# A change to a kernel

A Trainium2 kernel in Tile. Each change is traced through the code before it is run; then its result is given, and at the end why.

## The inputs

From the reference program:

~~~python
kernel_name = 'mk_gnn_resnorm_d2_gnn_r8_4030f5'
~~~

The reference program's inputs, by name, type and shape:

~~~text
x: float32 [12500, 32]
src: int32 [400000]
dst: int32 [400000]
edge_attr_16: float32 [400000, 16]
edge_attr_3: float32 [400000, 3]
L0_gnn_g1: float32 [32, 160]
L0_gnn_mu1: float32 [5, 3]
L0_gnn_sigma1: float32 [5, 3]
L0_gnn_root1: float32 [32, 32]
L0_gnn_b1: float32 [32]
L0_gnn_gam1: float32 [32]
L0_gnn_bet1: float32 [32]
L0_gnn_g2: float32 [32, 160]
L0_gnn_mu2: float32 [5, 3]
L0_gnn_sigma2: float32 [5, 3]
L0_gnn_root2: float32 [32, 32]
L0_gnn_b2: float32 [32]
L0_gnn_gam2: float32 [32]
L0_gnn_bet2: float32 [32]
L0_gnn_gs: float32 [32, 32]
L0_gnn_mus: float32 [1, 3]
L0_gnn_sigmas: float32 [1, 3]
L0_gnn_roots: float32 [32, 32]
L0_gnn_bs: float32 [32]
L0_gnn_gams: float32 [32]
L0_gnn_bets: float32 [32]
L1_gnn_Wf1: float32 [80, 64]
L1_gnn_bf1: float32 [64]
L1_gnn_Wf2: float32 [64, 64]
L1_gnn_bf2: float32 [64]
L1_gnn_Wn1: float32 [64, 64]
L1_gnn_bn1: float32 [64]
L1_gnn_Wn2: float32 [64, 32]
L1_gnn_bn2: float32 [32]
~~~

## The kernel

This version passes the check below. Parts that the changes do not touch are left out, as marked.

~~~python
from contextlib import ExitStack
import concourse.bass as bass
import concourse.tile as tile
from concourse import mybir
from concourse.bass import ds
from concourse.masks import make_identity
from concourse._compat import with_exitstack
F32 = mybir.dt.float32
F16 = mybir.dt.float16
F8 = mybir.dt.float8e4
I32 = mybir.dt.int32
AF = mybir.ActivationFunctionType
ALU = mybir.AluOpType
AX = mybir.AxisListType
ET = mybir.EngineType
PSUM = bass.MemoryType.PSUM
P = 128
NN = 12500
NE = 400000
NT = 98
NP = NT * P
NWIN = NP + P
NCOL = NE // P
NCH = 105
JC = 30
CB = [c * NCOL // NCH for c in range(NCH + 1)]
NG = 49
BB = [0, 1] + list(range(5, NCH + 1, 5))
NB = len(BB) - 1
BW = 5 * JC
MC = 7
NM = NCH // MC
SL = NG * P
PAY = 77
# ... lines 35 to 40 stand in the diff
DONE = object()
def run(*gens):
    gens = [g for g in gens if g is not None]
    while gens:
        gens = [g for g in gens if next(g, DONE) is not DONE]
def batch_of(c):
    b = max(k for k in range(NB) if BB[k] <= c)
    return b, (c - BB[b]) * JC
def few(gen, n, after=0):
    for _ in range(after):
        yield
    for _ in range(n):
        if next(gen, DONE) is DONE:
            return
        yield
@with_exitstack
def gnn_kernel(ctx: ExitStack, tc: tile.TileContext, I, out, dbg=None):
    nc = tc.nc
    dbg = dbg or {}
    nch = dbg.get("nch", NCH)
    cp = ctx.enter_context(tc.tile_pool(name="cp", bufs=1))
    def ctile(shape, dt, name, pool=None):
        return (pool or cp).tile(shape, dt, tag=name, name=name)
    scr = [nc.dram_tensor(f"scr{c}", (SL, PAY), F32).ap() for c in range(NCH)]
    sld = [nc.dram_tensor(f"sld{c}", (SL,), F16).ap() for c in range(NCH)]
    bcd = [nc.dram_tensor(f"bcd{m}", (NG, MC, P), F16).ap() for m in range(NM)]
    hot = [nc.dram_tensor(f"hot{m}", (7, P, MC, 3, 7, P), F8).ap() for m in range(NM)]
    y1d = nc.dram_tensor("y1d", (NWIN, 65), F32).ap()
    y2d = nc.dram_tensor("y2d", (NWIN, 32), F32).ap()
    hdd = nc.dram_tensor("hdd", (NWIN, 64), F32).ap()
    hsd = nc.dram_tensor("hsd", (NWIN, 65), F32).ap()
    d1d = nc.dram_tensor("d1d", (P, NT, 65), F32).ap()
    s1d = nc.dram_tensor("s1d", (NWIN, 193), F32).ap()
    s2d = nc.dram_tensor("s2d", (NWIN, 160), F32).ap()
    hd1 = nc.dram_tensor("hd1", (NP, 32), F32).ap()
    r1d = nc.dram_tensor("r1d", (P, NT, 65), F32).ap()
    x1d = nc.dram_tensor("x1d", (NWIN, 64), F16).ap()
    ident = ctile([P, P], F32, "ident")
    make_identity(nc, ident)
    ident16 = ctile([P, P], F16, "ident16")
    nc.vector.tensor_copy(ident16, ident)
    tri = ctile([P, P], F16, "tri")
    nc.gpsimd.memset(tri, 1.0)
    nc.gpsimd.affine_select(out=tri, in_=tri, compare_op=ALU.is_gt, fill=0.0, base=0,
                            pattern=[[1, P]], channel_multiplier=-1)
    iota_h = ctile([P, 256], F16, "iota_h")
    nc.gpsimd.iota(iota_h, pattern=[[1, 256]], base=1, channel_multiplier=0, allow_small_or_imprecise_dtypes=True)
    iota_p = ctile([P, 2], F32, "iota_p")
    nc.gpsimd.iota(iota_p, pattern=[[P, 2]], base=1, channel_multiplier=1, allow_small_or_imprecise_dtypes=True)
    pm = ctile([P, 1], F32, "pm")
    nc.vector.tensor_single_scalar(pm, iota_p[:, 0:1], NN - (NT - 1) * P + 0.5, op=ALU.is_lt)
    ones_r = ctile([1, P], F32, "ones_r")
    ones_m = ctile([P, P], F32, "ones_m")
    zt = ctile([P, 7 * PAY], F32, "zt")
    mmax = ctile([P, JC], F32, "mmax")
# ... lines 96 to 112 left out
    def zero_table(d):
        run(zero_parts(d))
# ... lines 115 to 153 left out
    class Conv:
# ... lines 155 to 171 left out
        def rows(self, c):
# ... lines 173 to 183 left out
            yield from self.load_sb(c)
        def last_rows(self, c):
            self.load_blk(c)
            yield
            yield from self.rows(c)
# ... lines 189 to 332 left out
    def first_conv(qp, bp, wp, pp):
# ... lines 334 to 385 left out
        def roots():
# ... lines 387 to 390 left out
            for g in range(26):
                if g < 25:
                    nt = min(4, NT - 4 * g)
                    k = 32 * nt
                    tp = pp.tile([P, P], F32, tag="misc", name=f"rt{g}", bufs=2)
                    nc.tensor.transpose(tp[:k, :], xt[:, 4 * g:4 * g + nt, :].rearrange("p t f -> p (t f)"), ident)
                    tss[g] = wp.tile([P, P], F32, tag=("ny", "nz")[g % 2], name=f"rts{g}", bufs=1)
                    nc.scalar.copy(tss[g][:k, :], tp[:k, :])
                if g > 0:
                    o = 4 * g - 4
                    nt = min(4, NT - o)
                    k = 32 * nt
                    ts = tss.pop(g - 1)
                    po = pp.tile([P, 4, 64], F32, tag="misc", name=f"ro{g}", bufs=2)
                    nc.tensor.matmul(po[:, :nt, :], ts[:k, :], wbd[:k, :nt, :], start=True, stop=True)
                    rs = ros[g % 2]
                    nc.vector.tensor_add(rs[:, :nt, 0:64], po[:, :nt, :],
                                         brow[:, None, :].to_broadcast([P, nt, 64]))
                    nc.sync.dma_start(r1d[:, o:o + nt, :], rs[:, :nt, :])
                yield
        def batch(b):
# ... lines 412 to 447 left out
            def squares(k):
                r = []
                for d in range(3):
                    i = 3 * k + d
                    sq = wp.tile([P, BW], F32, tag="sq", name=f"sq{b}_{i}", bufs=5)[:, :w]
                    nc.scalar.activation(sq, e3[:, d, :], AF.Square, bias=nmu[:, i:i + 1])
                    r.append(sq)
# ... lines 455 to 553 left out
        with tc.manual_schedule(engines={ET.PE, ET.DVE, ET.Activation, ET.SP}):
# ... lines 555 to 563 left out
            next(first)
            load_e16(0)
            run(zero_scr(0), load_wc())
# ... lines 567 to 574 left out
            next(first)
            next(first)
            run(place(0), first)
            wg = rg = xg = zg = iter(())
            us = cv.units()
            early = {ready(b) + 3: b for b in range(NBT - 1) if ready(b) < nch}
            for i in range(-2, nch + 3):
# ... lines 582 to 589 left out
                if i == -1:
                    run(xg)
# ... lines 592 to 600 left out
                run(xg if i == -2 else None,
# ... lines 602 to 611 left out
                    few(first_block(wp, pp, 2, early[i]), 10, 1) if i in early else None,
# ... lines 613 to 616 left out
                if i == 0:
                    for b in range(NBT - 1):
                        if ready(b) < nch:
                            late(ready(b), BT * P * (b + 1))
                    c = (nch - 1) // MC * MC
                    if done_blocks(c):
                        late(c, done_blocks(c) * Update.BT * P)
                if i == nch - 1:
                    unfit(wp, pp)
            for b in range(len(early), NBT):
                run(first_block(wp, pp, 2, b))
# ... lines 628 to 636 left out
    def tiles(b):
        return slice(BT * b, BT * b + BT)
# ... lines 639 to 648 left out
    def ready(b):
        return -(-BT * P * (b + 1) * NCH // NN) + 1
    def done_blocks(c):
        return min(6, NN * c // NCH // (Update.BT * P))
    class Norm:
# ... lines 654 to 659 left out
        def sums(self, pp, z, tag, bufs, name):
            k = 448 // self.n
            t = pp.tile([P, k, self.n], F32, tag=tag, name=self.name + name, bufs=bufs)
            for o in range(0, BT, k):
                nc.tensor.matmul(t, ones_m, z[:, o:o + k, :], start=o == 0, stop=o + k == BT)
# ... lines 665 to 670 left out
        def block(self, wp, pp, tag, bufs, b, z, sq):
            if b == 0:
# ... lines 673 to 675 left out
                nc.vector.tensor_scalar_mul(self.piv, self.piv, 1.0 / (BT * P))
            nc.vector.tensor_sub(z, z, self.piv[:, None, :].to_broadcast([P, BT, self.n]))
            if b == NBT - 1:
                nc.vector.tensor_scalar_mul(z[:, BT - 1, :], z[:, BT - 1, :], pm)
            nc.scalar.activation(sq, z, AF.Square)
            yield
            ts = [self.sums(pp, v, tag, bufs, f"{b}_{q}") for q, v in enumerate((z, sq))]
# ... lines 683 to 696 left out
            nc.vector.tensor_sub(self.of, bet, t)
    def first_block(wp, pp, bufs, b):
        t = tiles(b)
        z = wp.tile([P, BT, 65], F32, tag="nz", name=f"nz{b}", bufs=1)
        nc.sync.dma_start(z, r1d[:, t, :])
        y = wp.tile([P, BT, 65], F32, tag="ny", name=f"ny{b}", bufs=1)
        nc.sync.dma_start(y, nodes(y1d)[:, t, :])
        yield
        yield
        nc.vector.tensor_copy(cnt[:, t], y[:, :, 64])
        nc.vector.tensor_scalar_max(rc[:, t], cnt[:, t], 1.0)
        nc.vector.reciprocal(rc[:, t], rc[:, t])
        nc.vector.tensor_mul(y[:, :, 0:64], y[:, :, 0:64], rc[:, t, None].to_broadcast([P, BT, 64]))
        nc.vector.tensor_add(z[:, :, 0:64], z[:, :, 0:64], y[:, :, 0:64])
        yield
        yield from nm1.block(wp, pp, "misc", bufs, b, z[:, :, 0:64], y[:, :, 0:64])
        nc.sync.dma_start(d1d[:, t, :], z)
        yield
    def second_block(wp, pp, bufs, b, r2):
        t = tiles(b)
        y = wp.tile([P, BT, 32], F32, tag="ny", name=f"nw{b}", bufs=1)
        nc.sync.dma_start(y, nodes(y2d)[:, t, :])
        yield
        yield
        nc.vector.tensor_mul(y, y, rc[:, t, None].to_broadcast([P, BT, 32]))
        nc.vector.tensor_add(r2[:, t, :], r2[:, t, :], y)
        yield
        yield from nm2.block(wp, pp, "misc", bufs, b, r2[:, t, :], y)
    def second_roots(wp, pp, bufs, r2):
        for g in range(25):
            nt = min(4, NT - 4 * g)
            k, t = 32 * nt, slice(4 * g, 4 * g + nt)
            tp = pp.tile([P, P], F32, tag="misc", name=f"la{g}", bufs=bufs)
            nc.tensor.transpose(tp[:k, :], r2[:, t, :].rearrange("p t f -> p (t f)"), ident)
            yield
            ts = wp.tile([P, P], F32, tag="lts", name=f"lb{g}")
            nc.scalar.copy(ts[:k, :], tp[:k, :])
            yield
            po = pp.tile([P, 4, 32], F32, tag="misc", name=f"lo{g}", bufs=bufs)
            nc.tensor.matmul(po[:, :nt, :], ts[:k, :], rw2[:k, :nt, :], start=True, stop=True)
            yield
            nc.scalar.copy(r2[:, t, :], po[:, :nt, :])
            nc.gpsimd.tensor_add(r2[:, t, :], r2[:, t, :], b2b[:, None, :].to_broadcast([P, nt, 32]))
            yield
    def elu(pool, t, res, tag, bufs, name):
        p = pool.tile([P, BT, 32], F32, tag=tag, name=name + "p", bufs=bufs)
        n = pool.tile([P, BT, 32], F32, tag=tag, name=name + "n", bufs=bufs)
        nc.scalar.activation(n, t, AF.Relu, scale=-1.0)
        nc.scalar.activation(n, n, AF.Exp, scale=-1.0)
        nc.scalar.activation(p, t, AF.Relu)
        nc.vector.scalar_tensor_tensor(res, n, -1.0, p, op0=ALU.add, op1=ALU.add)
    def layer_norm(pool, z, tag, bufs, name):
        nt = z.shape[1]
        sh = [P, nt, 32]
# ... lines 751 to 763 stand in the diff
            t = tiles(b)
            sh = [P, BT, 32]
            v = wp.tile(sh, F32, tag="nv", name=f"hv{b}")
            nc.vector.tensor_mul(v, hs[:, t, 0:32], nm1.sc[:, None, 0:32].to_broadcast(sh))
            nc.vector.tensor_add(v, v, nm1.of[:, None, 0:32].to_broadcast(sh))
            elu(wp, v, r2[:, t, :], "ne", 4, f"h{b}")
            nc.scalar.copy(htab[:, t, 0:32], r2[:, t, :])
            nc.gpsimd.tensor_sub(htab[:, t, 32:64], r2[:, t, :], htab[:, t, 0:32])
            nc.sync.dma_start(nodes(hd1)[:, t, :], r2[:, t, :])
            yield
    def shortcut():
        for b in range(NBT):
            t = tiles(b)
            sh = [P, BT, 32]
            nc.gpsimd.tensor_mul(hs[:, t, 32:64], hs[:, t, 32:64], nm1.sc[:, None, 32:64].to_broadcast(sh))
            yield
            nc.gpsimd.tensor_add(hs[:, t, 32:64], hs[:, t, 32:64], nm1.of[:, None, 32:64].to_broadcast(sh))
            yield
    def second_conv(wp, pp, htab):
        cv = Conv(wp, pp, htab, 5, 6, False, gt2, 80, 2, y2d, False, 1, 2)
        with tc.manual_schedule(engines={ET.PE, ET.DVE, ET.Activation, ET.SP, ET.Pool}):
            nc.sync.dma_start(hs[:, tiles(0), :], d1d[:, tiles(0), :])
            cv.load_hot(0)
            cv.load_blk(0)
            nc.sync.dma_start(hs[:, tiles(1), :], d1d[:, tiles(1), :])
            for g in range(1, HL):
                cv.load_hot(g)
            for b in range(2, NBT):
                nc.sync.dma_start(hs[:, tiles(b), :], d1d[:, tiles(b), :])
            if nch > 1:
                cv.load_blk(1)
            fn = first_norm(wp, htab)
            run(few(fn, 2))
            us, lp, sp = cv.units(), second_roots(wp, pp, 3, r2), shortcut()
            early = {ready(b) + 3: b for b in range(NBT - 1) if ready(b) < nch}
            for c in range(nch + 3):
                run(few(us, 7),
                    fn if c == 0 else None,
                    cv.tail(c - 2) if 0 <= c - 2 < nch else None,
                    few(lp, max(2, 100 // max(1, nch - 1) + 1), 5) if c > 0 else None,
                    few(sp, 14 // max(1, nch - 1) + 1, 5) if c > 0 else None,
                    few(second_block(wp, pp, 3, early[c], r2), 9, 1) if c in early else None)
                if c == 0:
                    nc.sync.dma_start(x1, nodes(I["x"]))
                if c + 2 < nch:
                    cv.load_blk(c + 2)
                if 0 <= c - 3 < nch:
                    cv.put(c - 3)
            run(lp, sp)
            for b in range(len(early), NBT):
                run(second_block(wp, pp, 3, b, r2))
            nm2.scale(wp, gam2, bet2)
    def second_norm(wp, pp):
        sh = [P, BT, 32]
        for b in range(NBT):
            t = tiles(b)
            nc.gpsimd.tensor_add(hs[:, t, 32:64], hs[:, t, 32:64], nm2.of[:, None, :].to_broadcast(sh))
            v = wp.tile(sh, F32, tag="es", name=f"xv{b}", bufs=3)
            nc.vector.tensor_mul(v, r2[:, t, :], nm2.sc[:, None, :].to_broadcast(sh))
# ... lines 823 to 829 stand in the diff
            if "x1" in dbg:
                nc.sync.dma_start(nodes(dbg["x1"])[:, t, :], x1[:, t, :])
            nc.gpsimd.tensor_add(x1[:, t, :], x1[:, t, :], bn2[:, None, :].to_broadcast(sh))
    def flow(wp, pp, mp2):
        nm = (nch + MC - 1) // MC
        NU = NG * nm
        blks, bcs, wins, hots, dhs, ess, xss, tvs, vals, pds, pss, psrs, hds, blts, sps = ({} for _ in range(15))
        his = [ctile([P, MC, 129], F16, f"hi{k}", wp) for k in range(3)]
        for h in his:
            nc.vector.memset(h[:, :, 128:129], 1.0)
        wf = wp.tile([P, 2, 2, 64], F32, tag="t", name="wf", bufs=3)
        for k in range(2):
            for q in range(4):
                for h in range(2):
                    r = 32 if ((q < 2) == (k == 0)) == (h == 0) else 0
                    nc.sync.dma_start(wf[32 * q:32 * q + 32, k, h, :], I["Wf1"][r:r + 32, :])
        wfs = ctile([P, 2, 2, P], F16, "wfs", wp)
        load_bn2()
        load_update_weights()
        wv = wf.rearrange("p k h f -> p k (h f)")
        nc.vector.tensor_copy(wfs[:, 0], wv)
        nc.vector.tensor_sub(wfs[:, 1], wv, wfs[:, 0])
        def load_blk(g):
            m, s = divmod(g, NG)
            n = 4 if s % 7 == 0 else 3
            t = wp.tile([P, MC, 4, PAY], F32, tag="blk", name=f"fb{g}", bufs=3)
            blts[g] = (t, n)
            for k in range(n):
                blks[g + k] = t[:, :, k, :]
            for i in range(MC):
                nc.sync.dma_start(t[:, i, 0:n], scr[m * MC + i].rearrange("(r s) w -> r s w", s=NG)[:, s:s + n, :])
                yield
        def load_hot(g):
            m, u = divmod(g // 7, 7)
            if g // 7 % 3 < 2:
                t = wp.tile([P, MC, 3, 7, P], F8, tag="hot", name=f"fh{g}")
            else:
                t = mp2.tile([P, MC, 3, 7, P], F8, tag="r2", name=f"fh{g}")
            for k in range(7):
                hots[g + k] = t[:, :, :, k, :]
            for i in range(MC):
                nc.sync.dma_start(t[:, i], hot[m][u][:, i])
                yield
        def load_bc(g):
            m, s = divmod(g, NG)
            bcs[g] = wp.tile([P, MC, P], F16, tag="bc", name=f"fc{g}", bufs=5)
            nc.sync.dma_start(bcs[g], bcd[m][s].rearrange("c r -> (c r)").partition_broadcast(P))
        def load_win(m, i):
            if i == 0:
                wins[m] = wp.tile([P, MC, 64], F16, tag="win", name=f"fw{m}")
            nc.sync.dma_start(wins[m][:, i, :], x1d[ds(base_reg(m * MC + i, ET.SP), P), :])
        def node_hots(g):
            dhs[g] = wp.tile([P, MC, P], F16, tag="dt", name=f"fd{g}", bufs=3)
            nc.vector.tensor_scalar(dhs[g], bcs.pop(g), iota_p[:, 0:1], None, op0=ALU.is_equal)
        def edge_hots(g):
# ... lines 885 to 927 left out
                    for l in range(2):
                        nc.tensor.matmul(v, xs[:, i, :], wfs[:, l, i // 4, :], start=(l == 0), stop=(l == 1))
                nc.vector.tensor_tensor(t[:, i0:i1], pr[:, :n], blk[:, i0:i1, None, 0:64].to_broadcast([P, n, 2, 64]),
                                        op=ALU.add)
            tv = t.rearrange("p c h f -> p c (h f)")
            nc.scalar.activation(tv, tv, AF.Relu)
            tvs[g] = tv
        def split(g):
            tv, hi = tvs.pop(g), his[g % 3]
            nc.scalar.copy(hi[:, 0:MC - 1, 0:128], tv[:, 0:MC - 1])
            yield
            nc.vector.tensor_copy(hi[:, MC - 1, 0:128], tv[:, MC - 1])
            lo = wp.tile([P, MC, P], F16, tag="lo", name=f"lo{g}", bufs=3)
            nc.gpsimd.tensor_sub(lo, tv, hi[:, :, 0:128])
            vals[g] = (hi, lo)
            yield
        def sums(g):
            m, s = divmod(g, NG)
            (hi, lo), es, ht = vals.pop(g), ess.pop(g), hots.pop(g)
            if s == 0:
                pds[m] = pp.tile([P, MC, 64], F32, tag="pd", name=f"pd{m}", bufs=1)
            pd = pds[m]
            psr = pss[g] = pp.tile([P, 2, 65], F32, tag="psr", name=f"psr{g}", bufs=2)
            for i in range(MC):
                nc.tensor.matmul(pd[:, i, :], ht[:, i, 2, :], hi[:, i, 0:64], start=(s == 0 and i == 0), stop=False,
                                 skip_group_check=True)
                nc.tensor.matmul(pd[:, i, :], ht[:, i, 2, :], lo[:, i, 0:64], start=False, stop=(s == NG - 1),
                                 skip_group_check=True)
                for h in range(2):
                    nc.tensor.matmul(psr[:, h, :], es[:, i, 128 * h:128 * h + 128], hi[:, i, 64:129],
                                     start=(i == 0 and h == 0), stop=False, skip_group_check=True)
                    nc.tensor.matmul(psr[:, h, 0:64], es[:, i, 128 * h:128 * h + 128], lo[:, i, 64:128],
                                     start=False, stop=(i == MC - 1), skip_group_check=True)
            blks.pop(g)
        def pack(g):
            m, s = divmod(g, NG)
            pk = wp.tile([P, 2, 65], F32, tag="pk", name=f"pk{g}")
            nc.scalar.copy(pk, pss.pop(g))
            psrs[g] = pk
            if s == NG - 1:
                hd = wp.tile([P, MC, 64], F32, tag="hd", name=f"hd{m}")
                nc.scalar.copy(hd, pds.pop(m))
                hds[m] = hd
        def keep(g):
            s = g % NG
            v = hs[:, 2 * s:2 * s + 2, :]
            if g < NG:
                nc.gpsimd.tensor_copy(v, psrs.pop(g))
            else:
                nc.gpsimd.tensor_add(v, v, psrs.pop(g))
        with tc.manual_schedule(engines={ET.PE, ET.DVE, ET.Activation, ET.SP, ET.Pool}):
            run(load_hot(0), load_blk(0), load_blk(4))
            update_weights(wp, pp)
            second_norm(wp, pp)
# ... lines 982 to 987 stand in the diff
                if g > -7:
                    k = g - g % 7 + 7
                    if g % 7 == 4 and k + 7 < NU:
                        lh = load_hot(k + 7)
                    if g % 7 == 1 and 0 < k < NU:
                        lb[0] = load_blk(k)
                    if g % 7 == 5 and 0 < k < NU:
                        lb[1] = load_blk(k + 4)
                    run(few(lb[0], 2), few(lb[1], 2), few(lh, 1))
                if g + 8 < NU:
                    load_bc(g + 8)
                if 0 <= g and 7 <= g % NG < 14 and g // NG + 1 < nm:
                    load_win(g // NG + 1, g % NG - 7)
                if 0 <= g + 1 < NU:
                    pre(g + 1)
                if 0 <= g - 2 < NU:
                    pack(g - 2)
                if 0 <= g + 3 < NU:
                    rows(g + 3)
                sp = split(g + 1) if 0 <= g + 1 < NU else iter(())
                next(sp, DONE)
                if 0 <= g < NU:
                    edge_hots(g)
                if 0 <= g + 4 < NU:
                    node_hots(g + 4)
                next(sp, DONE)
                if 0 <= g - 2 < NU:
                    keep(g - 2)
                if 0 <= g - 1 < NU:
                    sums(g - 1)
                m, s = divmod(g - 4, NG)
                if m > 0 and s % 3 == 0 and s < 3 * MC:
# ... lines 1020 to 1028 stand in the diff
                    next(steps)
            for k in range(early, Update.NBK):
                up.load(k)
            run(steps)
    def load_update_weights():
        nc.sync.dma_start(wfe[0:64, :], I["Wf2"])
        nc.sync.dma_start(wfe[64:65, :], I["bf2"].rearrange("(a f) -> a f", a=1))
        nc.sync.dma_start(wn1, I["Wn1"])
        nc.sync.dma_start(bn1, I["bn1"].rearrange("(f a) -> f a", a=1))
        nc.sync.dma_start(wn2, I["Wn2"])
    def load_bn2():
        nc.sync.dma_start(bn2, I["bn2"].partition_broadcast(P))
    def update_weights(wp, pp):
        tp = pp.tile([64, 65], F32, tag="psr", name="wt", bufs=2)
        nc.tensor.transpose(tp, wfe, ident[0:65, 0:65])
        ws = wp.tile([64, 65], F32, tag="pk", name="wfet")
        nc.scalar.copy(ws, tp)
        pw = pp.tile([65, 64], F32, tag="psr", name="ww", bufs=2)
        nc.tensor.matmul(pw, ws, wn1, start=True, stop=True)
        nc.scalar.copy(wu, pw)
        for w, v in ((wu16, wu), (w216, wn2)):
            nc.scalar.copy(w[:, 0], v)
            nc.gpsimd.tensor_sub(w[:, 1], v, w[:, 0])
    class Update:
# ... lines 1053 to 1059 stand in the diff
        def load(self, k):
            o, n = k * self.BT, min(self.BT, NT - k * self.BT)
            j, r = k // 6, k % 6
            if j not in self.hbt:
                self.hbt[j] = self.wp.tile([P, 6 * self.BT, 64], F32, tag="hot", name=f"hb{j}")
            self.hbs[k] = self.hbt[j][:, r * self.BT:r * self.BT + n, :]
            nc.sync.dma_start(self.hbs[k], nodes(hdd)[:, o:o + n, :])
        def prepare(self, k):
            o = k * self.BT
            v = hs[:, o:min(o + self.BT, NT), :]
            n = v.shape[1]
            nc.gpsimd.tensor_add(v[:, :, 64], v[:, :, 64], cnt[:, o:o + n])
            nc.vector.tensor_add(v[:, :, 0:64], v[:, :, 0:64], self.hbs.pop(k))
            hp = [self.wp.tile([P, self.BT, 65], F16, tag="bc", name=f"hp{k}_{l}", bufs=5) for l in range(2)]
            nc.scalar.copy(hp[0][:, 0:n], v)
            nc.gpsimd.tensor_sub(hp[1][:, 0:n], v, hp[0][:, 0:n])
            self.hps[k] = hp
        def size(self, g):
            return min(4, NT - 4 * g)
        def flip(self, g):
            nt = self.size(g)
            k, o = divmod(4 * g, self.BT)
            xp = self.pp.tile([65, 2, 4, P], F16, tag="xp", name=f"uxp{g}", bufs=3)
            for l in range(2):
                for t in range(nt):
                    nc.tensor.transpose(xp[:, l, t, :], self.hps[k][l][:, o + t, :], ident16)
            self.xps[g] = xp
        def keep(self, g):
            nt = self.size(g)
            xp = self.xps.pop(g)
            xs = self.wp.tile([65, 2, 4, P], F16, tag="es", name=f"uxs{g}", bufs=3)
            nc.scalar.copy(xs[:, 0, :nt], xp[:, 0, :nt])
            nc.vector.tensor_copy(xs[:, 1, :nt], xp[:, 1, :nt])
            self.xss[g] = xs
        def layer1(self, g):
            nt = self.size(g)
            xs = self.xss.pop(g)
            f1 = self.pp.tile([64, 4, P], F32, tag="pr", name=f"uf1{g}", bufs=2)
            for l in range(2):
                for w in range(2):
                    nc.tensor.matmul(f1[:, :nt], wu16[:, w], xs[:, l, :nt], start=(l + w == 0), stop=(l + w == 2))
            f2 = self.wp.tile([64, 4, P], F32, tag="t", name=f"uf2{g}", bufs=3)
            hi = self.wp.tile([64, 4, P], F16, tag="xs", name=f"uhi{g}", bufs=3)
            lo = self.wp.tile([64, 4, P], F16, tag="lo", name=f"ulo{g}", bufs=3)
            nc.scalar.activation(hi[:, :nt], f1[:, :nt], AF.Relu, bias=bn1)
            nc.scalar.activation(f2[:, :nt], f1[:, :nt], AF.Relu, bias=bn1)
            nc.gpsimd.tensor_sub(lo[:, :nt], f2[:, :nt], hi[:, :nt])
            self.his[g] = (hi, lo)
        def layer2(self, g):
            nt = self.size(g)
            po = self.pp.tile([P, 4, 32], F32, tag="psr", name=f"upo{g}", bufs=2)
            parts = self.his.pop(g)
            for t in range(nt):
                for l in range(2):
                    for w in range(2):
                        nc.tensor.matmul(po[:, t, :], parts[l][:, t, :], w216[:, w], start=(l + w == 0),
                                         stop=(l + w == 2))
            v = x1[:, 4 * g:4 * g + nt, :]
# ... lines 1118 to 1145 stand in the diff
        t = pp.tile([1, P], F32, tag="misc", name="uft", bufs=2)
        nc.tensor.transpose(t, m, ident)
        w = wp.tile([1, 1], F32, tag="ufw", name="ufw")
        nc.vector.tensor_reduce(w, t, axis=AX.X, op=ALU.max)
        nc.vector.tensor_single_scalar(flag, w, float(P), op=ALU.is_gt)
    def if_unfit():
        v = nc.values_load(flag[0:1, 0:1], min_val=0, max_val=1,
                           skip_runtime_bounds_check_because="the flag is a comparison's result")
        return tc.If(v > 0)
    class Any:
        def __init__(self, wp, pp):
            self.wp, self.pp = wp, pp
            self.low = ctile([P, P], F32, "low", wp)
            nc.gpsimd.memset(self.low, 1.0)
            nc.gpsimd.affine_select(out=self.low, in_=self.low, compare_op=ALU.is_gt, fill=0.0, base=0,
                                    pattern=[[-1, P]], channel_multiplier=1)
        def load(self, c):
            self.n = {}
            for k in ("src", "dst"):
                i = self.wp.tile([P, JC], I32, tag="gi" + k, name="gi" + k)
                nc.sync.dma_start(i, I[k].rearrange("p (c j) -> p c j", j=JC)[:, ds(c, 1), :]
                                  .rearrange("p a j -> p (a j)"))
                f = self.wp.tile([P, JC], F32, tag="gf" + k, name="gf" + k)
                nc.vector.tensor_copy(f, i)
                x = self.wp.tile([P, JC], F32, tag="gx" + k, name="gx" + k)
                nc.vector.tensor_scalar(x, f, 0.0, BIG, op0=ALU.is_lt, op1=ALU.mult)
                nc.vector.tensor_add(x, x, f)
                nc.vector.tensor_copy(i, x)
                self.n[k] = (f, x, i)
            self.valid = self.wp.tile([P, JC], F32, tag="gv", name="gv")
            nc.vector.tensor_single_scalar(self.valid, self.n["dst"][0], 0.0, op=ALU.is_ge)
        def rows(self, table, k, j, w, dt, tag):
            t = self.wp.tile([P, w], dt, tag=tag, name=tag)
            nc.vector.memset(t, 0.0)
            nc.gpsimd.indirect_dma_start(
                out=t, out_offset=None, in_=table,
                in_offset=bass.IndirectOffsetOnAxis(ap=self.n[k][2][:, j:j + 1], axis=0),
                bounds_check=NN - 1, oob_is_err=False)
            return t
        def weights(self, c, j, k0, nk):
            e3 = self.wp.tile([P, 3], F32, tag="ge", name="ge")
            nc.sync.dma_start(e3, I["ea3"].rearrange("p d (c j) -> p c d j", j=JC)[:, ds(c, 1), :, j]
                              .rearrange("p a d -> p (a d)"))
            d = self.wp.tile([P, nk, 3], F32, tag="gd", name="gd")
            r = slice(3 * k0, 3 * k0 + 3 * nk)
            nc.vector.tensor_add(d, e3[:, None, :].to_broadcast([P, nk, 3]),
                                 nmu[:, r].rearrange("p (k d) -> p k d", d=3))
            nc.vector.tensor_mul(d, d, d)
            nc.vector.tensor_mul(d, d, wsc[:, r].rearrange("p (k d) -> p k d", d=3))
            w = self.wp.tile([P, nk], F32, tag="gw", name="gw")
            nc.vector.tensor_reduce(w, d, axis=AX.X, op=ALU.add)
            nc.scalar.activation(w, w, AF.Exp)
            nc.vector.tensor_scalar_mul(w, w, self.valid[:, j:j + 1])
            return w
# ... lines 1200 to 1261 left out
        with tc.tile_pool(name="g2", bufs=1) as wp, tc.tile_pool(name="gp2", bufs=1, space=PSUM) as pp:
            any_ = Any(wp, pp)
            wce = ctile([16, 2, 64], F32, "wce", wp)
            wxe = ctile([64, 2, 64], F32, "wxe", wp)
            bce = ctile([1, 2, 64], F32, "bce", wp)
            for h in range(2):
                nc.sync.dma_start(wce[:, h, :], I["Wf1"][64:80, :])
                nc.sync.dma_start(wxe[32 * (1 - h):32 * (1 - h) + 32, h, :], I["Wf1"][0:32, :])
                nc.sync.dma_start(wxe[32 * h:32 * h + 32, h, :], I["Wf1"][32:64, :])
                nc.sync.dma_start(bce[:, h, :], I["bf1"].rearrange("(a f) -> a f", a=1))
            zero_table(hdd)
            zero_table(hsd)
            with tc.For_i(0, nch, 1) as c:
                any_.load(c)
                for j in range(JC):
                    x = wp.tile([P, 64], F32, tag="gx2", name="gx2")
                    for k, e in enumerate(("src", "dst")):
                        r = any_.rows(x1d, e, j, 64, F16, "gr" + e)
                        nc.vector.tensor_add(x[:, 32 * k:32 * k + 32], r[:, 0:32], r[:, 32:64])
                    xp = pp.tile([64, P], F32, tag="gxp", name="gxp")
                    nc.tensor.transpose(xp, x, ident)
                    xs = wp.tile([64, P], F32, tag="gxs", name="gxs")
                    nc.vector.tensor_copy(xs, xp)
                    e = wp.tile([16, P], F32, tag="ge16", name="ge16")
                    nc.sync.dma_start(e, I["ea16"][ds(c, 1), j // 6, 16 * (j % 6):16 * (j % 6) + 16, :]
                                      .rearrange("a k p -> (a k) p"))
                    pc = pp.tile([P, 2, 64], F32, tag="gpc", name="gpc")
                    nc.tensor.matmul(pc, e, wce, start=True, stop=False)
                    nc.tensor.matmul(pc, xs, wxe, start=False, stop=False)
                    nc.tensor.matmul(pc, ones_r, bce, start=False, stop=True)
                    v = wp.tile([P, 2, 65], F32, tag="gvv", name="gvv")
                    nc.vector.tensor_scalar_max(v[:, :, 0:64], pc, 0.0)
                    nc.vector.memset(v[:, :, 64:65], 1.0)
                    nc.vector.tensor_scalar_mul(v, v, any_.valid[:, j:j + 1])
                    any_.add(hdd, "dst", j, v[:, 0, 0:64], 64)
                    any_.add(hsd, "src", j, v[:, 1, :], 65)
            nc.sync.dma_start(hs, nodes(hsd))
    def any_update():
        with tc.tile_pool(name="g5", bufs=2) as wp, tc.tile_pool(name="gp5", bufs=1, space=PSUM) as pp:
            load_update_weights()
            update_weights(wp, pp)
            nc.vector.tensor_add(hs[:, :, 64], hs[:, :, 64], cnt)
            for t in range(NT):
                hb = wp.tile([P, 64], F32, tag="hb", name="ghb")
                nc.sync.dma_start(hb, hdd[t * P:t * P + P, :])
                nc.vector.tensor_add(hs[:, t, 0:64], hs[:, t, 0:64], hb)
                xp = pp.tile([65, P], F32, tag="xp", name="ghp")
                nc.tensor.transpose(xp, hs[:, t, :], ident)
                xs = wp.tile([65, P], F32, tag="xs", name="ghx")
                nc.vector.tensor_copy(xs, xp)
                f1 = pp.tile([64, P], F32, tag="f1", name="gf1")
                nc.tensor.matmul(f1, wu, xs, start=True, stop=True)
                f2 = wp.tile([64, P], F32, tag="f2", name="gf2")
                nc.scalar.activation(f2, f1, AF.Relu, bias=bn1)
                po = pp.tile([P, 32], F32, tag="po", name="gpo")
# ... lines 1317 to 1323 stand in the diff
        hs = ctile([P, NT, 65], F32, "hs", pool)
        xtab1 = ctile([P, NT, 64], F16, "xtab1", pool)
        wfe = ctile([65, 64], F32, "wfe", pool)
        wn1 = ctile([64, 64], F32, "wn1", pool)
        bn1 = ctile([64, 1], F32, "bn1", pool)
        wn2 = ctile([64, 32], F32, "wn2", pool)
        bn2 = ctile([P, 32], F32, "bn2", pool)
        wu = ctile([65, 64], F32, "wu", pool)
        wu16 = ctile([65, 2, 64], F16, "wu16", pool)
        w216 = ctile([64, 2, 32], F16, "w216", pool)
    x1 = hs = xtab1 = wfe = wn1 = bn1 = wn2 = bn2 = wu = wu16 = w216 = None
    cnt = ctile([P, NT], F32, "cnt")
    rc = ctile([P, NT], F32, "rc")
    nm1, nm2 = Norm(64, "n1"), Norm(32, "n2")
    flag = ctile([1, 1], I32, "flag")
    gt1 = ctile([96, 2, 64], F32, "gt1")
    gt2 = ctile([80, 2, 32], F32, "gt2")
    with tc.tile_pool(name="q1", bufs=1) as qp, tc.tile_pool(name="b1", bufs=2) as bp, \
            tc.tile_pool(name="w1", bufs=2) as wp, tc.tile_pool(name="ps1", bufs=1, space=PSUM) as pp:
        first_conv(qp, bp, wp, pp)
    with tc.tile_pool(name="mid", bufs=1) as mp:
        mid_tiles(mp)
        with tc.tile_pool(name="mid2", bufs=1) as mp2:
            r2 = ctile([P, NT, 32], F32, "r2", mp2)
            with tc.tile_pool(name="ht", bufs=1) as htp:
                htab = ctile([P, NT, 64], F16, "htab", htp)
                with tc.tile_pool(name="w2", bufs=2) as wp, tc.tile_pool(name="ps2", bufs=1, space=PSUM) as pp:
                    dump_table("y1", y1d)
                    second_conv(wp, pp, htab)
                    dump_table("h", hd1)
            dump_table("y2", y2d)
            with tc.tile_pool(name="w3", bufs=2) as wp, tc.tile_pool(name="ps3", bufs=1, space=PSUM) as pp:
                flow(wp, pp, mp2)
    with if_unfit():
        any_conv(I["x"], 6, 0, True, s1d, y1d, gt1, 96)
        dump_table("y1", y1d)
        with tc.tile_pool(name="midg", bufs=1) as mp:
            mid_tiles(mp)
            with tc.tile_pool(name="midg2", bufs=1) as mp2:
                r2 = ctile([P, NT, 32], F32, "r2", mp2)
                with tc.tile_pool(name="g3", bufs=2) as wp, tc.tile_pool(name="gp3", bufs=1, space=PSUM) as pp:
                    for b in range(NBT):
                        run(first_block(wp, pp, 2, b))
                    nm1.scale(wp, gam1, bet1)
                    nc.sync.dma_start(hs, d1d)
                    run(first_norm(wp, xtab1), shortcut())
                    dump_table("h", hd1)
                any_conv(hd1, 5, 6, False, s2d, y2d, gt2, 80)
                dump_table("y2", y2d)
                with tc.tile_pool(name="g4", bufs=2) as wp, tc.tile_pool(name="gp4", bufs=1, space=PSUM) as pp:
                    run(second_roots(wp, pp, 3, r2))
                    for b in range(NBT):
                        run(second_block(wp, pp, 3, b, r2))
                    nm2.scale(wp, gam2, bet2)
                    nc.sync.dma_start(x1, nodes(I["x"]))
# ... lines 1379 to 1404 left out
def kernel(**inputs):
    import numpy as np
    import concourse.bacc as bacc
    from concourse.bass_utils import run_bass_kernel_spmd
# ... lines 1409 to 1419 left out
~~~

## The check

Each version is built for the chip and then run in the instruction-level simulator with its race detector on. The run must end, and the outputs must be finite and agree with the reference within bounds. A version can fail by a data race, a semaphore race, a deadlock, NaN or inf, wrong values, a read of memory that it has not written, or a refusal by the build. The simulator fills memory that was never written with NaN and refuses most reads of bytes that still belong to an earlier tile. Tile gives a tile its slot at its first write; tiles of one tag take their slots in the order in which the code first writes them, while other ready work may be reordered; a deadlock over slots is found when the kernel is built.

## Change 1, to the kernel above

~~~diff
--- before.py
+++ after.py
@@ -35,6 +35,7 @@
 BIG = 1.0e6
 LP = 690
 OFF = 5
+UP = 1
 HL = 8
 BT = 14
 NBT = NT // BT
@@ -751,13 +752,17 @@
         mean = pool.tile([P, nt], F32, tag="lmean", name=name + "m")
         nc.vector.tensor_reduce(mean, z, axis=AX.X, op=ALU.add)
         nc.vector.tensor_scalar_mul(mean, mean, 1.0 / 32)
+        yield
         nc.vector.tensor_sub(z, z, mean[:, :, None].to_broadcast(sh))
         sq = pool.tile(sh, F32, tag=tag, name=name + "q", bufs=bufs)
         nc.scalar.activation(sq, z, AF.Square)
+        yield
         var = pool.tile([P, nt], F32, tag="lvar", name=name + "v")
         nc.vector.tensor_reduce(var, sq, axis=AX.X, op=ALU.add)
         nc.vector.tensor_scalar(var, var, 1.0 / 32, 1e-5, op0=ALU.mult, op1=ALU.add)
+        yield
         r = rsqrt(pool, var, name)
+        yield
         nc.vector.tensor_mul(z, z, r[:, :, None].to_broadcast(sh))
     def first_norm(wp, htab):
         for b in range(NBT):
@@ -823,7 +828,7 @@
             nc.vector.tensor_add(v, v, hs[:, t, 32:64])
             elu(wp, v, r2[:, t, :], "t", 3, f"x{b}")
             nc.vector.tensor_add(x1[:, t, :], x1[:, t, :], r2[:, t, :])
-            layer_norm(wp, x1[:, t, :], "t", 3, f"ln1_{b}")
+            run(layer_norm(wp, x1[:, t, :], "t", 3, f"ln1_{b}"))
             nc.scalar.copy(xtab1[:, t, 0:32], x1[:, t, :])
             nc.gpsimd.tensor_sub(xtab1[:, t, 32:64], x1[:, t, :], xtab1[:, t, 0:32])
             nc.sync.dma_start(nodes(x1d)[:, t, :], xtab1[:, t, :])
@@ -982,6 +987,7 @@
             for i in range(MC):
                 load_win(0, i)
             up = Update(wp, pp)
+            steps = up.run()
             early = done_blocks((nm - 1) * MC)
             lh, lb = iter(()), [iter(()), iter(())]
             for g in range(-8, NU + 3):
@@ -1020,9 +1026,8 @@
                     put_rows(hdd, (m - 1) * MC + s // 3, hds[m - 1][:, s // 3, :])
                 if 0 <= g - NU + 12 < early:
                     up.load(g - NU + 12)
-            steps = up.run()
-            if early:
-                next(steps)
+                if g >= NU - UP and early:
+                    next(steps)
             for i in range(MC):
                 put_rows(hdd, (nm - 1) * MC + i, hds[nm - 1][:, i, :])
                 if early:
@@ -1053,7 +1058,7 @@
         BT = 12
         NBK = -(-NT // BT)
         NG = -(-NT // 4)
-        ENDS = (5, 11, 17, 21, 24)
+        ENDS = (5, 12, 19, 24)
         def __init__(self, wp, pp):
             self.wp, self.pp = wp, pp
             self.hbt, self.hbs, self.hps, self.xps, self.xss, self.f2s, self.his, self.los = ({} for _ in range(8))
@@ -1118,28 +1123,33 @@
             nc.vector.tensor_add(v, v, po[:, :nt, :])
             if g in self.ENDS:
                 i = self.ENDS.index(g)
-                finish(self.wp, 4 * self.ENDS[i - 1] + 4 if i else 0, 4 * g + nt, "t", 3)
+                run(self.fin)
+                self.fin = finish(self.wp, 4 * self.ENDS[i - 1] + 4 if i else 0, 4 * g + nt, "t", 3)
         def run(self):
             self.prepare(0)
-            for g in range(self.NG + 3):
-                if g % 3 == 1 and g // 3 + 1 < self.NBK:
+            self.fin = iter(())
+            for g in range(self.NG + 4):
+                if g % 3 == 0 and g // 3 + 1 < self.NBK:
                     self.prepare(g // 3 + 1)
                 if g < self.NG:
                     self.flip(g)
                 if 0 <= g - 1 < self.NG:
-                    self.layer1(g - 1)
-                if g < self.NG:
-                    self.keep(g)
-                if 0 <= g - 3 < self.NG:
-                    self.layer2(g - 3)
+                    self.keep(g - 1)
+                if 0 <= g - 2 < self.NG:
+                    self.layer1(g - 2)
+                if 0 <= g - 4 < self.NG:
+                    self.layer2(g - 4)
+                next(self.fin, DONE)
                 yield
+            run(self.fin)
             dump("hs", hs)
     def finish(wp, a, e, tag, bufs):
-        layer_norm(wp, x1[:, a:e, :], tag, bufs, f"ln2_{a}")
+        yield from layer_norm(wp, x1[:, a:e, :], tag, bufs, f"ln2_{a}")
         f = min(e, NT - 1)
         nc.sync.dma_start(out[a * P:f * P, :].rearrange("(t p) f -> p t f", p=P), x1[:, a:f, :])
         if e == NT:
             nc.sync.dma_start(out[f * P:NN, :], x1[0:NN - f * P, f, :])
+        yield
     def unfit(wp, pp):
         m = wp.tile([P, 1], F32, tag="late", name="ufm")
         nc.vector.tensor_reduce(m, mmax, axis=AX.X, op=ALU.max)
@@ -1317,7 +1327,7 @@
                 nc.tensor.matmul(po, f2, wn2, start=True, stop=True)
                 nc.vector.tensor_add(x1[:, t, :], x1[:, t, :], po)
             for a in range(0, NT, BT):
-                finish(wp, a, a + BT, "sq", 2)
+                run(finish(wp, a, a + BT, "sq", 2))
     def mid_tiles(pool):
         nonlocal x1, hs, xtab1, wfe, wn1, bn1, wn2, bn2, wu, wu16, w216
         x1 = ctile([P, NT, 32], F32, "x1", pool)
~~~

### Trace

1. Hunks in order.
 - `UP = 1`: a new constant.
 - `layer_norm` gains four `yield`s and becomes a generator. It touches tags `lmean`, `lvar`, the caller's tag (`"t"` bufs 3, or `"sq"` bufs 2) and whatever `rsqrt` allocates.
 - `second_norm` wraps its call in `run(...)`.
 - `flow` creates `steps = up.run()` before the loop and steps it inside the loop when `g >= NU - UP`.
 - `ENDS` becomes (5, 12, 19, 24).
 - `layer2` drains and replaces `self.fin`. `Update.run` shifts `prepare`, `keep`, `layer1`, `layer2` and adds `next(self.fin, DONE)`. This touches `bc`, `es`, `xs`, `lo`, `t` and PSUM `xp`, `pr`, `psr`.
 - `finish` becomes a generator, and `any_update` wraps it in `run`.

2. Is any generator created but never driven? A bare call would emit nothing and leave `out` unwritten. The printed callers are `run(layer_norm(...))` in `second_norm`, `yield from layer_norm` in `finish`, `run(finish(...))` in `any_update`, and `self.fin = finish(...)`. The name `run` inside the methods `layer2` and `run` is the module function, because class scope does not enclose method bodies. `self.fin = iter(())` is set on the first `next(steps)`, ahead of any `layer2`. All printed calls are driven; lines 1379 to 1404 are left out.

3. How many trips happen where? NU = 49·15 = 735. `g >= 734` with g up to 737 gives four trips, index 0 to 3. The `put_rows` loop gives seven more, index 4 to 10, and `run(steps)` takes 11 to 28. `early = done_blocks(98)`: 12500·98//105 = 11666, over 1536 is 7, so min gives 6 and the condition is true.

4. Does `prepare` read blocks not yet loaded? `up.load(0..5)` is issued at g = 723 to 728. Trip 0 runs `prepare(0)` and, as 0 % 3 == 0, `prepare(1)`. Trips 3, 6, 9, 12 run k = 2 to 5, and trip 15 runs `prepare(6)`. Loads 6, 7, 8 are written after trip 10, ahead of trip 15. `prepare(8)` at trip 21 has n = 98−96 = 2, and `flip(24)` reads o = 0, nt = 2 of it. Every `hbs.pop(k)` finds its key.

5. Does `prepare` read `hs` before `keep` has finished its sums? At g = 734 the last `keep` was `keep(732)`, s = 46, tiles 92 and 93. Blocks 0 and 1 are tiles 0 to 23, finished at s = 11. At g = 737 `prepare(2)` takes tiles 24 to 35. The remaining keeps write tiles 94 to 97 at g = 735 and 736, needed only by blocks 7 and 8 at trips 18 and 21. The regions are disjoint and Tile tracks the accesses, so the sums are complete.

6. Do the `hdd` loads miss the last windows? The final `put_rows` writes windows 98 to 104; blocks 0 to 5 end at row 72·128 = 9216, and window 98 starts near 11666. Those loads are also where they were. Blocks 6 to 8 load after all seven puts.

7. Slots of `bc` (5). `load_bc` ends at g = 726, and `node_hots(734)` at g = 730 is the last reader, before trip 0. Each `prepare` takes two. Blocks 0 and 1 use four; block 2 at trip 3 takes the fifth and then the slot of hp0_0, whose last reader is `flip(2)` at trip 2. Block 3 at trip 6 takes hp0_1 and hp1_0; block 1's last flip is `flip(5)` at trip 5. The pattern repeats, since `prepare(k+1)` comes at trip 3k, after all flips of block k−1. No wait points forward in an in-order engine stream.

8. Slots of `es` (3) while the flow is still running. `keep(0)` of Update comes at trip 1, g = 735. There `sums(734)` is written before the steps, so `ess` is empty by then. In steady state `keep(g-1)` allocates and `layer1(g-2)` frees, so two are live.

9. PSUM. `xp` (3): `flip(g)` then `keep(g-1)`, two live; the flow's `rows` ended at g = 731 and `pre` at 733, though the unprinted body of those functions holds the exact `xp` reader. `pr` (2): `f1` lives inside one `layer1`, first at g = 736, after the last `pre`. `psr` (2): `layer2(0)` is at trip 4, after `pack(734)` at g = 736 evacuated the last sums. `pd` is its own tag and is not shared with any of these.

10. `xs` and `lo` (3): `layer1(g-2)` allocates before `layer2(g-4)` in the same trip, so three are live: g−2, g−3, g−4. The new tile takes the slot of g−5, whose `layer2` was written one trip earlier. That is exactly three and no more. `lo` of the flow: the last is consumed by `sums(734)` at g = 735, before `layer1(0)` at 736.

11. `t` (3): can `sq` held over a `yield` block `f2`? `layer1` writes one `f2` per trip, read by the Pool subtract in the same call. `sq` is written in stage 2, and read by `tensor_reduce(var, sq)` in stage 3, one trip later. Between them one `f2` is written. The order f2, sq, f2', read of sq, f2'' fits in three slots, and f2'' reuses f2. It closes.

12. Sizes with the new ENDS: spans are 0–24, 24–52, 52–80, 80–98. The largest `sq` is 28·32·4 = 3584 bytes. The flow's tile in `t`, viewed as c, h, f with MC, 2, 64, is 7·2·64·4 = 3584. The tag does not grow on that reading, though its allocation line is not printed. `lmean` and `lvar` grow from 96 to 112 bytes, which is small; the total cannot be formed.

13. Does `finish` read `x1` before its adds, or get overlapped? `layer2(5)` at trip 9 adds tiles 20 to 23 and then makes the generator for 0 to 24; stage 1 follows in the same trip. Stages 2 to 5 fall at trips 10 to 13. Meanwhile `layer2` writes tiles from 24 on. The next span starts at trip 16 (`layer2(12)`), then 23, then 28. Seven trips exceed the six nexts the generator needs, and `run(self.fin)` drains it anyway. `range(self.NG + 4)` ends at 28, where `layer2(24)` runs, and the closing `run(self.fin)` finishes tiles 80 to 98: f = 97, and the tail rows go out through `if e == NT`. All rows of `out` are written.

14. `mean` and `r` live across yields in `lmean` and `rsqrt`'s own tag; only one `finish` is open at once, so no second allocation intrudes. `rsqrt`'s body is left out.

15. Forecast. No failing access was found. Operands, dtypes and engines are the former ones; only order moved. The Trainium skill's PSUM page warns about two engines on one bank, and Tile's dependencies cover that for the unchanged tags. The riskiest new access is `prepare(0)` and `prepare(1)` on `hs` while `keep` still accumulates; `v = hs[:, 2 * s:2 * s + 2, :]` with s of 46 and above closes it. Residual doubt lies in unprinted space and `rows`/`pre`. The version should pass.

Verdict before the run: it passes the check (chance of passing: 90 in 100).

### Result

The version passed the check.

## Why change 1 passed

A near version produced NaN or inf:

~~~text
output 0 (12500, 32): relative error nan (under 2e-2 is asked for); farthest at (6144, 0): nan for 1.692667841911316; 163840 of 400000 elements are not finite
~~~

From that version to this one:

~~~diff
--- before.py
+++ after.py
@@ -36,4 +36,5 @@
 LP = 690
 OFF = 5
+UP = 1
 HL = 8
 BT = 14
@@ -987,4 +988,5 @@
                 load_win(0, i)
             up = Update(wp, pp)
+            steps = up.run()
             early = done_blocks((nm - 1) * MC)
             lh, lb = iter(()), [iter(()), iter(())]
@@ -1025,7 +1027,6 @@
                 if 0 <= g - NU + 12 < early:
                     up.load(g - NU + 12)
-            steps = up.run()
-            if early:
-                next(steps)
+                if g >= NU - UP and early:
+                    next(steps)
             for i in range(MC):
                 put_rows(hdd, (nm - 1) * MC + i, hds[nm - 1][:, i, :])
@@ -1058,5 +1059,5 @@
         NBK = -(-NT // BT)
         NG = -(-NT // 4)
-        ENDS = (5, 11, 17, 21, 24)
+        ENDS = (5, 12, 19, 24)
         def __init__(self, wp, pp):
             self.wp, self.pp = wp, pp
@@ -1123,4 +1124,5 @@
             if g in self.ENDS:
                 i = self.ENDS.index(g)
+                run(self.fin)
                 self.fin = finish(self.wp, 4 * self.ENDS[i - 1] + 4 if i else 0, 4 * g + nt, "t", 3)
         def run(self):
~~~

The easiest place to break is the hand-over of `self.fin`. Since `finish` became a generator, its stores to `out` are issued only on the fifth `next`: four `yield`s in `layer_norm` come first. If `layer2` overwrites `self.fin` sooner, the rest is never emitted. That rule comes from the code.

The near version lacked `run(self.fin)` in `layer2` and had `ENDS = (5, 11, 17, 21, 24)`. Spans ending at 5 and 11 got six nexts each. The span 48 to 72 got four (21 − 17) and 72 to 88 got three (24 − 21), so their stores were dropped. The last span was drained by the closing `run(self.fin)`. Lost: 24 + 16 = 40 tiles, 40·128·32 = 163840 elements, starting at row 48·128 = 6144. The message gives exactly that count, and its farthest row is 6144.

Here `run(self.fin)` stands before the assignment, so each span completes whatever the gaps. The new `ENDS` has gaps 7, 7 and 5, which would just reach the store without the drain (not run). The earlier start is safe: blocks 0 and 1 of `hs` are complete at s = 11, while the keeps still to come write tiles 94 to 97.

On a chip. No chip run of this version is shown, and a pass in the simulator leaves that open.

The trace in hindsight. Step 13 decided it, by "`run(self.fin)` drains it anyway". In that step "Seven trips exceed the six nexts the generator needs" is false for the third span: from trip 23 to 28 there are five, which reach the store but not the generator's end; the drain supplies the rest. Step 15 ranked the `hs` access as riskiest, while the near version failed at the hand-over that step 13 had closed. Its "Operands, dtypes and engines are the former ones; only order moved" is false of the operands: the new `ENDS` also changes the spans of `x1` that `finish` normalises and stores, as step 12 lists. Steps 9, 12 and 14 leaned on left-out bodies (`rows`, `pre`, the flow's `t` allocation, `rsqrt`); the pass settles their slots and space for the build and the simulator.

To carry over. When a function that ends in a store becomes a generator stepped once per trip, count the nexts before its variable is reassigned, and look for a drain ahead of that assignment.
